# A change to a kernel

A Trainium2 kernel in Tile. Each change is traced through the code before it is run; then its result is given, and at the end why.

## The inputs

From the reference program:

~~~python
kernel_name = 'mk_hybrid_d1_jaxref_r4_5c9068'
~~~

The reference program's inputs, by name, type and shape:

~~~text
L0_attn_a_x: float32 [4, 1024, 256]
L0_attn_a_ln_gamma: float32 [256]
L0_attn_a_ln_beta: float32 [256]
L0_attn_a_w_qkv: float32 [256, 768]
L0_attn_a_b_qkv: float32 [768]
L0_attn_a_w_out: float32 [256, 256]
L0_attn_a_b_out: float32 [256]
L0_attn_b_Wk: float32 [64, 256]
L0_attn_b_Wv: float32 [64, 256]
L0_attn_b_Wq: float32 [64, 256]
L0_attn_b_Wo: float32 [256, 64]
L0_attn_b_ckw: float32 [64, 4]
L0_attn_b_ckb: float32 [64]
L0_attn_b_cvw: float32 [64, 4]
L0_attn_b_cvb: float32 [64]
L0_attn_b_cqw: float32 [64, 4]
L0_attn_b_cqb: float32 [64]
L0_attn_b_mW1: float32 [64, 64]
L0_attn_b_mW2: float32 [64, 64]
L0_attn_b_aW: float32 [64, 256]
L0_attn_b_ab: float32 [64]
L0_attn_b_eW: float32 [64, 256]
L0_attn_b_eb: float32 [64]
L0_attn_b_tW: float32 [64, 256]
L0_attn_b_tb: float32 [64]
L0_attn_b_norm_g: float32 [256]
L0_attn_b_gW: float32 [256, 256]
L0_attn_b_gb: float32 [256]
L0_ffn_weight: float32 [256, 256]
~~~

## The kernel

This version passes the check below. Parts that the changes do not touch are left out, as marked.

~~~python
from collections import deque
from contextlib import ExitStack
import concourse.bass as bass
import concourse.tile as tile
from concourse import mybir
from concourse.masks import make_identity
from concourse._compat import with_exitstack
F32 = mybir.dt.float32
AF = mybir.ActivationFunctionType
ALU = mybir.AluOpType
AX = mybir.AxisListType
PSUM = bass.MemoryType.PSUM
DRAM = bass.MemoryType.DRAM
P = 128
B, S, C = 4, 1024, 256
NT = S // P
H, HD = 16, 16
SL = 32
NG = H // 4
KR = HD + 1
VW = 8 * KR + SL - KR
D = 64
# ... lines 23 to 34 stand in the diff
    drp = ctx.enter_context(tc.tile_pool(name="drp", bufs=2, space=DRAM))
    ident = keep.tile([P, P], F32, name="ident")
    make_identity(nc, ident)
    nhalf = keep.tile([P, 8], F32, name="nhalf")
    G.memset(nhalf, -0.5)
    X = keep.tile([P, B, NT, C], F32, name="X")
    ffn = keep.tile([P, 2, C], F32, name="ffn")
    wo = keep.tile([P, 2, C], F32, name="wo")
    dq = [drk.tile([C, S], F32, name=f"dq{b}") for b in range(B)]
    dk = [drk.tile([C, S], F32, name=f"dk{b}") for b in range(B)]
    dv = [drk.tile([2, P, NT, VW], F32, name=f"dv{b}") for b in range(B)]
    dh = [drk.tile([P, 2, B, P], F32, name=f"dh{c}") for c in range(NT)]
    dzer = drk.tile([NG, N5], F32, name="dzer")
# ... lines 48 to 51 left out
        G.tensor_tensor(out=r[:, :n], in0=t[:, :n], in1=nhalf[:, :n], op=ALU.pow)
# ... lines 53 to 64 left out
    def norm_apply(dst, src, rn, n):
        r, nb = rn
        for i in range(n):
            A.activation(dst[i], src[i], AF.Identity, scale=r[:, i : i + 1], bias=nb[:, i : i + 1])
    def ffn_add(ps, hT):
        for cc in range(2):
            T.matmul(ps, lhsT=hT[:, cc, :], rhs=ffn[:, cc, :], start=cc == 0, stop=cc == 1)
# ... lines 72 to 75 left out
    cst = ctx.enter_context(tc.tile_pool(name="cst2", bufs=1))
    wvk = cst.tile([P, 2, P], F32, name="wvk")
    wqq = cst.tile([P, 2, P], F32, name="wqq")
    wae = cst.tile([P, 2, P], F32, name="wae")
    wt = cst.tile([P, 2, D], F32, name="wt")
    woT = cst.tile([D, C], F32, name="woT")
    gwT = cst.tile([P, 2, C], F32, name="gwT")
    gb_bc = cst.tile([P, C], F32, name="gb_bc")
    cw_vk = cst.tile([P, 5], F32, name="cw_vk")
    cw_qq = cst.tile([P, 5], F32, name="cw_qq")
    b_ae = cst.tile([P, 1], F32, name="b_ae")
    b_t = cst.tile([P, 1], F32, name="b_t")
    off = cst.tile([P, 2], F32, name="off")
    ident4 = cst.tile([P, 4, P], F32, name="ident4")
    oa = cst.tile([D, P], F32, name="oa")
    oe = cst.tile([P, P], F32, name="oe")
# ... lines 92 to 99 stand in the diff
    stp = ctx.enter_context(tc.tile_pool(name="stp", bufs=2))
    xsp = ctx.enter_context(tc.tile_pool(name="xsp", bufs=1))
    def new_state(c):
        s1 = stp.tile([P, B, 2, D], F32, tag="s1", name=f"s1_{c}")
        s2 = stp.tile([P, B, D], F32, tag="s2", name=f"s2_{c}")
        w2 = stp.tile([D, B, D], F32, tag="w2", name=f"w2_{c}")
        return s1, s2, w2
    state = new_state(0)
    slp = ctx.enter_context(tc.tile_pool(name="slp", bufs=1))
# ... lines 109 to 115 stand in the diff
        return pools["m"].tile(shape, F32, tag="m", name=name)
    kslots = [slp.tile([P, S], F32, name=f"kslot{i}") for i in range(5)]
    qslots = [slp.tile([P, N5], F32, name=f"qslot{i}") for i in range(3)]
    ngs = [slp.tile([P, SL], F32, name=f"ng{i}") for i in range(2)]
    def extra(t):
        return t.rearrange("(i r) n -> i r n", r=SL)[:, HD, :]
    units = [
        (k, b, tuple(range(g, g + N5 // w)))
        for k, (t0, w) in enumerate(BLOCKS)
        for b in range(B)
        for g in range(0, NG, N5 // w)
    ]
    U = len(units)
    vals, kS, qS, aS = {}, {}, {}, {}
    k_slot = {}
    for u, (k, b, gs) in enumerate(units):
        for e in range(len(gs)):
            k_slot[u, e] = len(k_slot) % len(kslots)
    def load_keys(u, groups):
        if u >= U:
            return
        k, b, gs = units[u]
        for e in groups:
            if e >= len(gs) or (u, e) in kS:
                continue
            kt = kS[u, e] = kslots[k_slot[u, e]]
            for i in range(4):
                h = 4 * gs[e] + i
                nc.sync.dma_start(kt[SL * i : SL * i + HD, :], dk[b][HD * h : HD * h + HD, :])
    def load_queries(u):
        if u >= U or u in qS:
            return
        k, b, gs = units[u]
        t0, w = BLOCKS[k]
        q = qS[u] = qslots[u % 3]
        nc.sync.dma_start(extra(q), dzer)
        for e, g in enumerate(gs):
            for i in range(4):
                h = 4 * g + i
                nc.sync.dma_start(
                    q[SL * i : SL * i + HD, e * w : (e + 1) * w], dq[b][HD * h : HD * h + HD, t0 : t0 + w]
                )
    def load_values(u):
        k, b, gs = units[u]
# ... lines 160 to 163 left out
    def maxima(u, n, pr):
        k, b, gs = units[u]
# ... lines 166 to 169 left out
        ps = pools["s"].tile([P, 2, N5], F32, tag="s", name=f"mx_{u}_{n}_{pr}")
        for e in range(2):
            o = SL * (2 * pr + e)
            T.matmul(
                ps[:, e, :], lhsT=qS[u][o : o + SL, j * P : (j + 1) * P],
                rhs=kt[o : o + SL, hf * N5 : (hf + 1) * N5], start=True, stop=True,
            )
        V.tensor_reduce(nms[u][:, hf, 2 * pr : 2 * pr + 2, j], ps, AX.X, ALU.max, negate=True)
    def maxima_rows(u):
# ... lines 179 to 187 left out
        for i in range(4):
            nc.sync.dma_start(
                qS[u][SL * i + HD : SL * i + KR, :].rearrange("o (j k r) -> o j k r", k=4, r=SL),
                d[:, 4 * i : 4 * i + 4, :].rearrange("k j r -> j k r").unsqueeze(0),
            )
    pts = {}
    def scores(u, kc, pr):
        k, b, gs = units[u]
        w = BLOCKS[k][1]
        ps = pools["s"].tile([P, 2, N5], F32, tag="s", name=f"sc_{u}_{kc}_{pr}")
        for g in range(len(gs)):
            for e in range(2):
                o = SL * (2 * pr + e)
# ... lines 201 to 204 left out
        pt = pts[u, kc, pr] = ptp.tile([P, 2, N5], F32, tag="pt", name=f"pt_{u}_{kc}_{pr}")
        A.activation(pt, ps, AF.Exp, scale=1.0 / HD**0.5)
    avs = {}
    def weigh(u, kc, parts):
        k, b, gs = units[u]
        if kc == 0 and parts[0] == 0:
            avs[u] = avp.tile([P, N5], F32, tag="av", name=f"av_{u}")
        v = vals[k, b, gs[0] // 2]
        w = N5 // 2
# ... lines 214 to 222 left out
        if kc == NT - 1 and parts[-1] == 1:
            a = pools["a"].tile([P, N5], F32, tag="a", name=f"a_{u}")
            V.tensor_copy(a, avs[u])
            for e, g in enumerate(gs):
                wb = BLOCKS[k][1]
                aS[k, b, g] = a[:, e * wb : (e + 1) * wb]
    xs_of = {}
    def finish(b, t):
        k = max(i for i, (t0, w) in enumerate(BLOCKS) if t0 <= t * P)
        o = t * P - BLOCKS[k][0]
        n = f"{b}_{t}"
        tp = mps([P, H, SL], f"tp_{n}")
        for g in range(NG):
            T.transpose(
                tp[:, 4 * g : 4 * g + 4, :].rearrange("p h s -> p (h s)"), aS[k, b, g][:, o : o + P], ident
# ... lines 238 to 283 stand in the diff
        tps = mps([P, P], f"tps_{n}")
# ... lines 285 to 309 stand in the diff
                    o = (2 * c + b) * P
                    T.matmul(ps[:, c, :, b], lhsT=w[:, o : o + P], rhs=ot, start=True, stop=True)
            c0 = BLOCKS[k][0] // P + h
# ... lines 313 to 319 stand in the diff
        return t
    hids = {}
    def chunk(c, box):
        wk, lp = pools["wk"], pools["lp"]
        full = [P, B, P]
        def work(name):
            return wk.tile(full, F32, tag="w", name=f"{name}_{c}")
        def own(name, shape=full, tag=None):
            return lp.tile(shape, F32, tag=tag or name, name=f"{name}_{c}")
        hidT = hids[c]
        def projected(w, name):
            ps = mps(full, f"{name}_{c}")
# ... lines 332 to 335 left out
        for what, w, cw in (("vk", wvk, cw_vk), ("qq", wqq, cw_qq)):
            ps = projected(w, f"{what}ps")
            r = wk.tile([P, B, P + 3], F32, tag="w", name=f"r{what}_{c}")
# ... lines 339 to 341 left out
                G.tensor_copy(r[:, :, 0:3], carry[what])
            A.copy(r[:, :, 3:], ps)
            carry[what] = small.tile([P, B, 3], F32, tag=f"cy{what}", name=f"cy{what}_{c}", bufs=2)
            G.tensor_copy(carry[what], r[:, :, P : P + 3])
            y = got[what] = own(what)
            A.activation(y, r[:, :, 0:P], AF.Identity, scale=cw[:, 0:1], bias=cw[:, 4:5])
            for j in range(1, 4):
# ... lines 349 to 360 stand in the diff
        nat = own("nat")
        A.copy(nat, ps)
        sq = wk.tile([P, B, D], F32, tag="w", name=f"sqk_{c}")
# ... lines 364 to 370 stand in the diff
        A.activation(oma, pa, AF.Identity, bias=off[:, 0:1])
        pe = mps(full, f"pe_{c}")
        T.matmul(flat(pe), lhsT=oe[D:, :], rhs=flat(sg)[D:, :], start=True, stop=True)
        eta = own("eta", tag="m2")
        A.activation(eta, pe, AF.Identity, bias=off[:, 1:2])
        V.tensor_copy(fe[:, :, 0:1], eta[:, :, 0:1])
        V.tensor_copy(x1[D:, :, 0:1], oma[D:, :, 0:1])
# ... lines 378 to 383 left out
            )
        scan(x1, eta, fe, slice(0, D))
        au1 = own("au1")
        scan(au1, oma, x1)
        au2 = own("au2")
        nc.sync.dma_start(au2[:D], au1[D:])
        nc.sync.dma_start(au2[D:], au1[:D])
# ... lines 391 to 400 stand in the diff
        for b in range(B):
            T.matmul(ps[:, b, :], lhsT=vk[D:, b, :], rhs=qq[D:, b, :], start=True, stop=True)
        kqm = own("kqm")
        V.tensor_mul(kqm, ps, ms)
        G.tensor_mul(qq, qq, au1)
        last = c + 1 == NT
        if not last:
            lT = small.tile([P, B], F32, tag="lT", name=f"lT_{c}")
            G.tensor_copy(lT, ls[:, :, P - 1])
            mT = small.tile([P, B], F32, tag="mT", name=f"mT_{c}")
            G.tensor_copy(mT, ms[:, :, P - 1])
            kl = own("kl")
# ... lines 413 to 432 stand in the diff
            T.matmul(zT[:, b, :], lhsT=s1[D:, b, 0, :], rhs=vk[D:, b, :], start=True, stop=True)
        aT = own("aT", [D, B, P])
        A.activation(aT, zT, AF.Tanh, scale=0.5)
        V.scalar_tensor_tensor(out=aT, in0=aT, scalar=1.0, in1=zT, op0=ALU.add, op1=ALU.mult)
        zn = mps([P, B, D], f"zn_{c}")
        for b in range(B):
            T.matmul(zn[:, b, :], lhsT=vk[D:, b, :], rhs=s1[D:, b, 0, :], start=True, stop=True)
        dra = own("dra", [P, 3, B, D])
        sn = own("sn", [P, B, D])
        A.activation(sn, zn, AF.Tanh, scale=0.5)
        V.scalar_tensor_tensor(out=dra[:, 2], in0=sn, scalar=1.0, in1=zn, op0=ALU.add, op1=ALU.mult)
# ... lines 444 to 451 stand in the diff
        rT = own("rT", [D, B, P], tag="sq")
        V.scalar_tensor_tensor(out=rT, in0=prT, scalar=0.5, in1=vk[:D], op0=ALU.mult, op1=ALU.subtract)
        prn = mps([P, B, D], f"prn_{c}")
        for b in range(B):
            T.matmul(prn[:, b, :], lhsT=aT[:, b, :], rhs=s2[:D, b, :], start=True, stop=True)
# ... lines 457 to 463 stand in the diff
        V.scalar_tensor_tensor(out=dra[:, 0], in0=t1, scalar=1.0, in1=da, op0=ALU.add, op1=ALU.mult)
        sq = own("sq", [P, 3, B, D])
        A.activation(sq, dra, AF.Square)
        ss = small.tile([P, 3, B], F32, tag="ss", name=f"ss_{c}")
        V.tensor_reduce(ss, sq, AX.X, ALU.add)
        n2 = small.tile([P, B], F32, tag="n2", name=f"n2_{c}")
        V.tensor_mul(n2, ss[:, 0, :], kk)
# ... lines 471 to 473 left out
        G.tensor_tensor(out=n2, in0=n2, in1=nhalf[:, :B], op=ALU.pow)
        wt_ = small.tile([P, B], F32, tag="wt", name=f"wt_{c}")
        V.scalar_tensor_tensor(out=wt_, in0=n2, scalar=1.0, in1=thn[:, c, :], op0=ALU.min, op1=ALU.mult)
        dzw = own("dzw", [P, B, 2, D])
        wb = wt_.unsqueeze(2).to_broadcast([P, B, D])
        V.tensor_mul(dzw[:, :, 0, :], dra[:, 0], wb)
        G.tensor_copy(dzw[:, :, 1, :], dzw[:, :, 0, :])
        rw = own("rw", [P, B, D])
        V.tensor_mul(rw, dra[:, 1], wb)
        if not last:
# ... lines 484 to 492 stand in the diff
            for b in range(B):
                T.matmul(p2[:, b, :], lhsT=d2[:, b, :], rhs=s2[:, b, :], start=True, stop=False)
                T.matmul(p2[:, b, :], lhsT=al[:, b, :], rhs=rw[:, b, :], start=False, stop=True)
            A.copy(after[1], p2)
            p1 = mps([P, B, D], f"p1_{c}")
            for b in range(B):
                T.matmul(p1[:, b, :], lhsT=d1[:, b, :], rhs=s1[:, b, 0, :], start=True, stop=False)
# ... lines 500 to 506 stand in the diff
            T.matmul(
                hp_[:, b, :], lhsT=dzw[:, b].rearrange("p e o -> p (e o)"), rhs=kqm[:, b, :], start=False, stop=True
            )
        h = own("h", tag="m1")
        A.activation(h, hp_, AF.Tanh, scale=0.5)
        V.scalar_tensor_tensor(out=h, in0=h, scalar=1.0, in1=hp_, op0=ALU.add, op1=ALU.mult)
        hau = own("hau", tag="m2")
        G.tensor_mul(hau, h, au2)
        if not last:
            pw = mps([D, B, D], f"pw_{c}")
            for b in range(B):
# ... lines 518 to 538 stand in the diff
        o2 = op.tile([P, B, C], F32, tag="o2", name=f"o2_{c}")
        gt = op.tile([P, B, C], F32, tag="gt", name=f"gt_{c}")
        ss = small.tile([P, B], F32, tag="oss", name=f"oss_{c}")
        for b in range(B):
            ps = mps([P, 2, C], f"ops_{c}_{b}")
            T.matmul(ps[:, 0, :], lhsT=ret[:, b, :], rhs=woT, start=True, stop=True)
            for cc in range(2):
                T.matmul(ps[:, 1, :], lhsT=hidT[:, cc, b, :], rhs=gwT[:, cc, :], start=cc == 0, stop=cc == 1)
# ... lines 547 to 553 stand in the diff
                out=gt[:, b, :], in0=o2[:, b, :], scalar=r[:, b : b + 1], in1=gt[:, b, :], op0=ALU.mult, op1=ALU.mult
# ... lines 555 to 579 stand in the diff
            for cc in range(2):
                ps = mps([P, P], f"{name}{cc}")
                T.transpose(ps[:, :rows], src[:rows, cc * P : (cc + 1) * P], ident[:rows, :rows])
                V.tensor_copy(dst[:, cc, :], ps[:, :rows])
        with nc.allow_non_contiguous_dma(reason="small constants"):
            for t, w_, b_, r in (
                (cw_vk, cvw, cvb, slice(0, D)), (cw_vk, ckw, ckb, slice(D, P)),
                (cw_qq, cqw, cqb, slice(0, D)), (cw_qq, cqw, cqb, slice(D, P)),
            ):
                nc.sync.dma_start(t[r, 0:4], w_)
# ... lines 590 to 594 left out
            ng_bc = sp.tile([P, C], F32, name="ng_bc")
            nc.sync.dma_start(ng_bc, row(norm_g))
            nc.sync.dma_start(gb_bc, row(gb))
        G.tensor_mul(gb_bc, gb_bc, ng_bc)
        G.tensor_scalar(b_ae, b_ae, 0.5, None, ALU.mult)
        for n, (dst, lo, hi) in enumerate(((wvk, Wv, Wk), (wqq, Wq, Wq), (wae, aW, eW))):
            t = sp.tile([P, C], F32, tag="nat", name=f"nat{n}")
# ... lines 602 to 612 stand in the diff
        nc.sync.dma_start(gn, gW.rearrange("(oc p) i -> p oc i", p=P))
        for oc in range(2):
            o = slice(oc * P, (oc + 1) * P)
            ps = mps([P, P], f"wops{oc}")
            T.transpose(ps[:D, :], wn[:, oc, :], ident)
            V.tensor_copy(woT[:, o], ps[:D, :])
            for ic in range(2):
# ... lines 620 to 626 stand in the diff
        G.memset(oe, 0.45 / D)
        G.memset(ot, 0.0)
        G.memset(ot[:D, 0:1], 1.0 / D)
        G.memset(ot[D:, 1:2], 1.0 / D)
        G.memset(off[:, 0:1], 0.95)
# ... lines 632 to 646 stand in the diff
        G.memset(m2, 0.0)
        nc.sync.dma_start(m1[:, D:], mW1)
        nc.sync.dma_start(m2[:, :D], mW2)
        s1, s2, w2 = state
        ps1 = mps([P, D], "m1ps")
        T.transpose(ps1, m1, ident[:D, :D])
# ... lines 653 to 665 stand in the diff
            wg = cst1.tile([P, 2, 3 * C], F32, name="wg")
            bqk = cst1.tile([P, 4], F32, name="bqk")
            bo = cst1.tile([P, C], F32, name="bo")
            lnp = s1_.enter_context(tc.tile_pool(name="lnp", bufs=2))
            hTp = s1_.enter_context(tc.tile_pool(name="hTp", bufs=1))
            cmp_ = s1_.enter_context(tc.tile_pool(name="cmp", bufs=4))
            vtp = s1_.enter_context(tc.tile_pool(name="vtp", bufs=1))
            xts = {}
            def load_x(b, hf):
                t = lnp.tile([P, 4, C], F32, tag="x", name=f"x_{b}_{hf}")
                nc.sync.dma_start(t, x[b, hf * N5 : (hf + 1) * N5, :].rearrange("(n p) c -> p n c", p=P))
# ... lines 677 to 680 left out
            zer = lnp.tile([NG, N5], F32, tag="h", name="zer")
# ... lines 682 to 691 left out
            with tc.tile_pool(name="set", bufs=1) as sp, tc.tile_pool(name="setp", bufs=2, space=PSUM) as spp:
                raw = sp.tile([P, 2, 3 * C], F32, name="raw")
                A.dma_start(raw, w_qkv.rearrange("(cc p) n -> p cc n", p=P))
                fw = sp.tile([P, 2, C], F32, name="fw")
# ... lines 696 to 699 left out
                bor = sp.tile([P, C], F32, name="bor")
                with nc.allow_non_contiguous_dma(reason="small constants"):
                    nc.sync.dma_start(gam, ln_gamma.rearrange("(cc p) -> p cc", p=P))
                    nc.sync.dma_start(bet, ln_beta.rearrange("(cc p) -> p cc", p=P))
                    nc.sync.dma_start(bqr, b_qkv[: 2 * C].rearrange("(n p) -> p n", p=P))
                    nc.sync.dma_start(bvT, b_qkv[2 * C :].rearrange("(n p) -> p n", p=P))
                    A.dma_start(bor, row(b_out))
                A.dma_start(wo, w_out.rearrange("(cc p) n -> p cc n", p=P))
                A.dma_start(fw, ffn_w.rearrange("(oc p) i -> p oc i", p=P))
# ... lines 709 to 720 left out
                G.tensor_copy(bvb, bvT.unsqueeze(2).to_broadcast([P, 2, P]))
                ps = spp.tile([P, C], F32, tag="fps", name="bops")
# ... lines 723 to 729 left out
                tot = spp.tile([P, 1], F32, tag="tot", name="tot", bufs=1)
                T.matmul(tot, lhsT=ones, rhs=asum, start=True, stop=True)
                sc = sp.tile([P, 3], F32, name="sc")
                V.tensor_scalar(sc[:, 0:1], tot, 1.0 / (C * C), 1e-5, ALU.mult, ALU.max)
                V.tensor_scalar(sc[:, 1:2], sc[:, 0:1], 0.5, None, ALU.mult)
                V.tensor_scalar(sc[:, 2:3], sc[:, 0:1], -0.5, None, ALU.mult)
                pos = sp.tile([P, 2, C], F32, name="pos")
# ... lines 737 to 739 left out
                for ic in range(2):
                    ps = spp.tile([P, C], F32, tag="fps", name=f"fps{ic}")
                    for oc in range(2):
                        T.transpose(ps[:, oc * P : (oc + 1) * P], pos[:, oc, ic * P : (ic + 1) * P], ident)
# ... lines 744 to 749 left out
            def project(b):
                hT = hTp.tile([P, 2, S], F32, tag="hT", name=f"hT_{b}")
                for hf in range(2):
                    if (b, hf) not in xts:
                        load_x(b, hf)
                    xt = xts[b, hf]
                    h = lnp.tile([P, 4, C], F32, tag="h", name=f"h_{b}_{hf}")
                    st = small.tile([P, 4, 6], F32, tag="ln_st", name=f"st_a{b}{hf}")
                    mv = small.tile([P, 4, 2], F32, tag="ln_mv", name=f"mv_a{b}{hf}")
                    r = small.tile([P, 6, 4], F32, tag="rr", name=f"rr_a{b}{hf}")
                    for i in range(4):
# ... lines 761 to 767 stand in the diff
                    G.tensor_mul(r[:, 2, :], r[:, 2, :], mv[:, :, 1])
                    G.tensor_scalar(r[:, 2, :], r[:, 2, :], EPS_LN, None, ALU.add)
# ... lines 770 to 788 stand in the diff
                    G.tensor_add(Xh, Xh, h)
                for n in (0, 2, 1, 3):
                    dst = (dq if n < 2 else dk)[b][(n % 2) * P : (n % 2) * P + P, :]
                    for hf in range(2):
                        o = slice(hf * N5, (hf + 1) * N5)
                        ps = mps([P, N5], f"cps_{b}_{n}_{hf}")
                        for cc in range(2):
                            T.matmul(
                                ps, lhsT=wg[:, cc, n * P : (n + 1) * P], rhs=hT[:, cc, o], start=cc == 0, stop=cc == 1
                            )
# ... lines 799 to 805 stand in the diff
                    ps = mps([P, 2, C], f"vps_{b}_{i}")
                    for e in range(2):
                        o = (i + e) * P
                        for cc in range(2):
                            T.matmul(
                                ps[:, e, :], lhsT=hT[:, cc, o : o + P], rhs=wg[:, cc, 2 * C :],
                                start=cc == 0, stop=cc == 1,
                            )
                    for e in range(2):
# ... lines 815 to 856 stand in the diff
                pend = None
                if todo:
                    mu, n = todo[0]
                    maxima(mu, n, 1 - pr)
                    if pr == 1:
                        todo.popleft()
                        if n == NT - 1:
                            pend = mu
                if u is not None:
                    scores(u, kc, pr)
                if pend is not None:
                    maxima_rows(pend)
            late = None
            def unit(u, halves):
                nonlocal late
                for kc in range(NT):
                    if kc == 0:
# ... lines 874 to 881 stand in the diff
                            load_values(u + 1)
                    for pr in range(2):
                        half(u, kc, pr)
                        if late is not None:
                            if halves:
                                weigh(*late, (pr,))
                            elif pr == 1:
                                weigh(*late, (0, 1))
                            if pr == 1 and late[1] == NT - 1:
                                ended(late[0])
                        yield pr
                    late = (u, kc)
                    if kc == NT - 2:
                        room_for(u)
            box = {"state": state}
# ... lines 897 to 915 stand in the diff
                pools["m"] = ph.enter_context(tc.tile_pool(name="mps", bufs=1, space=PSUM))
                sp2 = ph.enter_context(tc.tile_pool(name="set2", bufs=1))
                for u in range(2):
                    load_queries(u)
                    load_keys(u, (0,))
                load_values(0)
# ... lines 922 to 970 stand in the diff
_INS = [f'L0_attn_a_{n}' for n in _A] + [f'L0_attn_b_{n}' for n in _B] + ['L0_ffn_weight']
_OUTS = [((B, S, C), 'float32')]
def kernel(**inputs):
    import numpy as _np
    import concourse.bacc as _bacc
    import concourse.tile as _tile
    from concourse import mybir as _mybir
    from concourse.bass_utils import run_bass_kernel_spmd as _run
    nc = _bacc.Bacc("TRN2", target_bir_lowering=False, num_devices=1)
    arrays, args = {}, []
    for name in _INS:
        a = _np.ascontiguousarray(inputs[name])
        arrays[f"in_{name}_dram"] = a
        args.append(nc.dram_tensor(f"in_{name}_dram", a.shape, _mybir.dt.from_np(a.dtype), kind="ExternalInput").ap())
    for i, (shape, dtype) in enumerate(_OUTS):
        dt = _mybir.dt.from_np(_np.dtype(dtype))
        args.append(nc.dram_tensor(f"out_{i}_dram", shape, dt, kind="ExternalOutput").ap())
    with _tile.TileContext(nc) as tc:
        tile_hybrid(tc, *args)
# ... lines 990 to 992 left out
~~~

## The check

Each version is built for the chip and then run in the instruction-level simulator with its race detector on. The run must end, and the outputs must be finite and agree with the reference within bounds. A version can fail by a data race, a semaphore race, a deadlock, NaN or inf, wrong values, a read of memory that it has not written, or a refusal by the build. The simulator fills memory that was never written with NaN and refuses most reads of bytes that still belong to an earlier tile. Tile gives a tile its slot at its first write; tiles of one tag take their slots in the order in which the code first writes them, while other ready work may be reordered; a deadlock over slots is found when the kernel is built.

## Change 1, to the kernel above

~~~diff
--- before.py
+++ after.py
@@ -23,12 +23,22 @@
 N5 = 512
 EPS_LN = 1e-5
 BLOCKS = ((0, 512), (512, 256), (768, 256))
+class Counted:
+    def __init__(self, engine):
+        self.engine, self.columns = engine, 0
+    def matmul(self, out, **kw):
+        self.columns += max(2 * out.free_size(), 240)
+        self.engine.matmul(out, **kw)
+    def transpose(self, out, *args):
+        self.columns += max(2 * out.free_size(), 240)
+        self.engine.transpose(out, *args)
 @with_exitstack
 def tile_hybrid(ctx: ExitStack, tc: tile.TileContext, x, ln_gamma, ln_beta, w_qkv, b_qkv, w_out, b_out,
                 Wk, Wv, Wq, Wo, ckw, ckb, cvw, cvb, cqw, cqb, mW1, mW2, aW, ab, eW, eb, tW, tb,
                 norm_g, gW, gb, ffn_w, out):
     nc = tc.nc
-    V, G, A, T = nc.vector, nc.gpsimd, nc.scalar, nc.tensor
+    V, G, A = nc.vector, nc.gpsimd, nc.scalar
+    T = Counted(nc.tensor)
     keep = ctx.enter_context(tc.tile_pool(name="keep", bufs=1))
     small = ctx.enter_context(tc.tile_pool(name="small", bufs=4))
     drk = ctx.enter_context(tc.tile_pool(name="drk", bufs=1, space=DRAM))
@@ -92,8 +102,6 @@
     ot = cst.tile([P, 2], F32, name="ot")
     j1 = cst.tile([P, P], F32, name="j1")
     j2 = cst.tile([P, P], F32, name="j2")
-    k1 = cst.tile([P, P], F32, name="k1")
-    k2 = cst.tile([P, P], F32, name="k2")
     thn = cst.tile([P, NT, B], F32, name="thn")
     fe = cst.tile([P, B, P], F32, name="fe")
     x1 = cst.tile([P, B, P], F32, name="x1")
@@ -109,7 +117,7 @@
     vp = ctx.enter_context(tc.tile_pool(name="vp", bufs=2))
     ngp = ctx.enter_context(tc.tile_pool(name="ngp", bufs=2))
     ptp = ctx.enter_context(tc.tile_pool(name="ptp", bufs=4))
-    epp = ctx.enter_context(tc.tile_pool(name="epp", bufs=2))
+    epp = ctx.enter_context(tc.tile_pool(name="epp", bufs=1))
     avp = ctx.enter_context(tc.tile_pool(name="avp", bufs=1, space=PSUM))
     pools = {"a": ctx.enter_context(tc.tile_pool(name="asp", bufs=8))}
     def mps(shape, name):
@@ -238,46 +246,44 @@
             )
         rd = small.tile([P, H], F32, tag="rd", name=f"rd_{n}")
         V.reciprocal(rd, tp[:, :, 0])
-        at = epp.tile([P, H, HD], F32, tag="at", name=f"at_{n}")
+        at = epp.tile([P, H, HD], F32, tag=f"at{t % 2}", name=f"at_{n}")
         V.tensor_tensor(out=at, in0=tp[:, :, 1:KR], in1=rd.unsqueeze(2).to_broadcast([P, H, HD]), op=ALU.mult)
-        yield
+        yield 1
         tq = mps([P, 2, P], f"tq_{n}")
         for cc in range(2):
             T.transpose(tq[:, cc, :], at[:, 8 * cc : 8 * cc + 8, :].rearrange("p h d -> p (h d)"), ident)
-        aT = epp.tile([P, 2, P], F32, tag="tT", name=f"aT_{n}")
+        aT = epp.tile([P, 2, P], F32, tag=f"tT{t % 2}", name=f"aT_{n}")
         A.copy(aT, tq)
-        yield
+        yield 1
         po = mps([P, C], f"po_{n}")
         for cc in range(2):
             T.matmul(po, lhsT=aT[:, cc, :], rhs=wo[:, cc, :], start=cc == 0, stop=cc == 1)
         Xi = X[:, b, t, :]
         V.tensor_add(Xi, Xi, po)
         r = norm_stats([Xi], 1, f"c{n}")
-        hn = epp.tile([P, C], F32, tag="hn", name=f"hn_{n}")
+        hn = epp.tile([P, C], F32, tag=f"hn{t % 2}", name=f"hn_{n}")
         norm_apply([hn], [Xi], r, 1)
-        yield
-        yield
+        yield 2
         th = mps([P, 2, P], f"th_{n}")
         for cc in range(2):
             T.transpose(th[:, cc, :], hn[:, cc * P : (cc + 1) * P], ident)
-        hnT = epp.tile([P, 2, P], F32, tag="tT", name=f"hnT_{n}")
+        hnT = epp.tile([P, 2, P], F32, tag=f"tT{t % 2}", name=f"hnT_{n}")
         A.copy(hnT, th)
-        yield
+        yield 1
         pf = mps([P, C], f"pf_{n}")
         ffn_add(pf, hnT)
         V.tensor_add(Xi, Xi, pf)
         r = norm_stats([Xi], 1, f"d{n}")
-        hd = epp.tile([P, C], F32, tag="hn", name=f"hd_{n}")
+        hd = epp.tile([P, C], F32, tag=f"hn{t % 2}", name=f"hd_{n}")
         norm_apply([hd], [Xi], r, 1)
-        yield
-        yield
+        yield 2
         tg = mps([P, 2, P], f"tg_{n}")
         for cc in range(2):
             T.transpose(tg[:, cc, :], hd[:, cc * P : (cc + 1) * P], ident)
-        hdT = epp.tile([P, 2, P], F32, tag="tT", name=f"hdT_{n}")
+        hdT = epp.tile([P, 2, P], F32, tag=f"tT{t % 2}", name=f"hdT_{n}")
         A.copy(hdT, tg)
         nc.sync.dma_start(dh[t][:, :, b, :], hdT)
-        yield
+        yield 1
         if k not in xs_of:
             xs_of[k] = xsp.tile([P, BLOCKS[k][1] // P, 2, P], F32, tag="xs", name=f"xs_{k}")
         hf = slice(D * (b // 2), D * (b // 2) + D)
@@ -285,25 +291,24 @@
         for cc in range(2):
             T.matmul(tps[hf, :], lhsT=wt[:, cc, :], rhs=hdT[:, cc, :], start=cc == 0, stop=cc == 1)
         A.activation(xs_of[k][hf, o // P, b % 2, :], tps[hf, :], AF.Identity, bias=b_t[hf])
-        yield
+        yield 1
     carry = {}
     def theta(k):
         xs = xs_of.pop(k)
         n = BLOCKS[k][1] // P
         for h in range(0, n, 2):
             xh = xs[:, h : h + 2].rearrange("p c b t -> p (c b t)")
-            u = pools["th"].tile([P, N5], F32, tag="u", name=f"u_{k}_{h}")
+            u = pools["wk"].tile([P, N5], F32, tag="w", name=f"u_{k}_{h}")
             V.scalar_tensor_tensor(out=u, in0=xh, scalar=-1.0, in1=xh, op0=ALU.mult, op1=ALU.min)
             A.activation(u, u, AF.Exp)
-            w = pools["th"].tile([P, N5], F32, tag="w", name=f"w_{k}_{h}")
+            w = pools["wk"].tile([P, N5], F32, tag="w", name=f"w_{k}_{h}")
             V.tensor_scalar(w, u, 1.0, None, ALU.add)
-            yield
+            yield 1
             V.scalar_tensor_tensor(out=u, in0=w, scalar=-1.0, in1=u, op0=ALU.add, op1=ALU.subtract)
             A.activation(w, w, AF.Ln)
             G.tensor_sub(w, w, u)
             V.scalar_tensor_tensor(out=w, in0=xh, scalar=0.0, in1=w, op0=ALU.max, op1=ALU.add)
-            yield
-            yield
+            yield 2
             ps = mps([P, 2, 2, 2], f"thp_{k}_{h}")
             for c in range(2):
                 for b in range(2):
@@ -313,7 +318,7 @@
             V.tensor_scalar(
                 thn[:, c0 : c0 + 2, :], ps.rearrange("p c h b -> p c (h b)"), -0.01, None, ALU.mult
             )
-            yield
+            yield 1
     def load_hid(c):
         t = pools["hid"].tile([P, 2, B, P], F32, tag="hid", name=f"hid_{c}")
         nc.sync.dma_start(t, dh[c])
@@ -349,12 +354,12 @@
                 V.scalar_tensor_tensor(
                     out=y, in0=r[:, :, j : j + P], scalar=cw[:, j : j + 1], in1=y, op0=ALU.mult, op1=ALU.add
                 )
-            yield
+            yield 1
         vk, qq = got["vk"], got["qq"]
         ps = projected(wae, "aeps")
         sg = work("sg")
         A.activation(sg, ps, AF.Tanh, bias=b_ae, scale=0.5)
-        yield
+        yield 1
         ps = mps(full, f"natp_{c}")
         for b in range(B):
             T.transpose(ps[:, b, :], vk[:, b, :], ident)
@@ -364,7 +369,7 @@
         G.tensor_mul(sq, nat[:, :, D:], nat[:, :, D:])
         kk = small.tile([P, B], F32, tag="kk", name=f"kk_{c}")
         V.tensor_reduce(kk, sq, AX.X, ALU.add)
-        yield
+        yield 1
         pa = mps(full, f"pa_{c}")
         T.matmul(flat(pa), lhsT=oa, rhs=flat(sg)[:D, :], start=True, stop=True)
         oma = own("oma", tag="m1")
@@ -391,10 +396,10 @@
         el = small.tile([P, B], F32, tag="el", name=f"el_{c}")
         with nc.allow_non_contiguous_dma(reason="a column"):
             nc.sync.dma_start(el[D:, :], x1[:D, :, P - 1])
-        yield
+        yield 1
         ls = work("ls")
         scan(ls, eta, ident4)
-        yield
+        yield 1
         ms = own("ms")
         scan(ms, oma, ls)
         ps = mps(full, f"kqp_{c}")
@@ -413,20 +418,16 @@
             for t, o in ((lT, 0), (mT, D)):
                 G.tensor_mul(kl[:, :, o : o + D], nat[:, :, D:], t.unsqueeze(2).to_broadcast([P, B, D]))
             ds = []
-            for name, j, au, k, xe in (
-                ("d1", j1, au1, k1, x1[:, :, P - 1 : P]), ("d2", j2, au2, k2, el.unsqueeze(2))
-            ):
+            for name, j, au, xe in (("d1", j1, au1, x1[:, :, P - 1 : P]), ("d2", j2, au2, el.unsqueeze(2))):
                 d = own(name)
                 t = work(f"{name}t")
                 h = slice(0, D) if name == "d1" else slice(D, P)
                 G.tensor_mul(d, j.unsqueeze(1).to_broadcast(full), au[:, :, P - 1 : P].to_broadcast(full))
-                G.tensor_mul(
-                    t[h], k.unsqueeze(1).to_broadcast(full)[h], xe[h].to_broadcast([D, B, P])
-                )
+                G.tensor_mul(t[h], ident.unsqueeze(1).to_broadcast(full)[h], xe[h].to_broadcast([D, B, P]))
                 G.tensor_add(d[h], d[h], t[h])
                 ds.append(d)
             d1, d2 = ds
-        yield
+        yield 1
         s1, s2, w2 = box["state"]
         zT = mps([D, B, P], f"zT_{c}")
         for b in range(B):
@@ -444,8 +445,7 @@
         t1 = own("t1", [P, B, D])
         V.scalar_tensor_tensor(out=t1, in0=sn, scalar=-1.0, in1=dra[:, 2], op0=ALU.add, op1=ALU.mult)
         V.scalar_tensor_tensor(out=t1, in0=t1, scalar=-0.5, in1=sn, op0=ALU.mult, op1=ALU.add)
-        yield
-        yield
+        yield 2
         prT = mps([D, B, P], f"prT_{c}")
         for b in range(B):
             T.matmul(prT[:, b, :], lhsT=s2[:D, b, :], rhs=aT[:, b, :], start=True, stop=True)
@@ -457,7 +457,7 @@
         V.scalar_tensor_tensor(
             out=dra[:, 1], in0=prn, scalar=0.5, in1=nat[:, :, :D], op0=ALU.mult, op1=ALU.subtract
         )
-        yield
+        yield 1
         da = mps([P, B, D], f"da_{c}")
         for b in range(B):
             T.matmul(da[:, b, :], lhsT=rT[:, b, :], rhs=w2[:, b, :], start=True, stop=True)
@@ -484,9 +484,7 @@
             al = work("al")
             for t, o in ((mT, 0), (lT, D)):
                 G.tensor_mul(al[:, :, o : o + D], dra[:, 2], t.unsqueeze(2).to_broadcast([P, B, D]))
-        yield
-        yield
-        yield
+        yield 3
         if not last:
             after = new_state(c + 1)
             p2 = mps([P, B, D], f"p2_{c}")
@@ -500,7 +498,7 @@
                 T.matmul(p1[:, b, :], lhsT=kl[:, b, :], rhs=dzw[:, b, 0, :], start=False, stop=True)
             V.tensor_copy(after[0][:, :, 0, :], p1)
             A.copy(after[0][:, :, 1, :], p1)
-            yield
+            yield 1
         hp_ = mps(full, f"hp_{c}")
         for b in range(B):
             T.matmul(hp_[:, b, :], lhsT=s1[:, b].rearrange("p e o -> p (e o)"), rhs=qq[:, b, :], start=True, stop=False)
@@ -518,21 +516,20 @@
                 T.transpose(pw[:, b, :], after[1][:D, b, :], ident[:D, :D])
             A.copy(after[2], pw)
             box["state"] = after
-        yield
-        yield
+        yield 2
         ah = mps(full, f"ah_{c}")
         for b in range(B):
             T.matmul(ah[:, b, :], lhsT=aT[:, b, :], rhs=h[:D, b, :], start=True, stop=True)
         ahm = work("ahm")
         V.tensor_mul(ahm, ah, ms)
-        yield
+        yield 1
         rp = mps([D, B, P], f"rp_{c}")
         for b in range(B):
             T.matmul(rp[:, b, :], lhsT=s2[:, b, :], rhs=hau[:, b, :], start=True, stop=False)
             T.matmul(rp[:, b, :], lhsT=rw[:, b, :], rhs=ahm[:, b, :], start=False, stop=True)
         ret = box["ret", c] = pools["op"].tile([D, B, P], F32, tag="ret", name=f"ret_{c}")
         A.activation(ret, rp, AF.Copy, scale=0.5)
-        yield
+        yield 1
     def output(c, box):
         op = pools["op"]
         ret, hidT = box.pop(("ret", c)), hids.pop(c)
@@ -547,7 +544,7 @@
             A.copy(o2[:, b, :], ps[:, 0, :])
             V.tensor_add(gt[:, b, :], ps[:, 1, :], gb_bc)
             A.activation(ps[:, 0, :], o2[:, b, :], AF.Square, accum_out=ss[:, b : b + 1])
-            yield
+            yield 1
         r = rsqrt(ss, B, 1.0 / C, 1e-6, f"o{c}")
         for b in range(B):
             V.scalar_tensor_tensor(
@@ -555,25 +552,22 @@
             )
         Xc = X[:, :, c, :]
         G.tensor_add(Xc, Xc, gt)
-        yield
-        yield
+        yield 2
         xb = [X[:, b, c, :] for b in range(B)]
         rn = norm_stats(xb, B, f"e{c}")
         norm_apply([o2[:, b, :] for b in range(B)], xb, rn, B)
-        yield
-        yield
-        yield
+        yield 3
         for b in range(B):
             ps = mps([P, 2, P], f"oth_{c}_{b}")
             for cc in range(2):
                 T.transpose(ps[:, cc, :], o2[:, b, cc * P : (cc + 1) * P], ident)
-            hT = epp.tile([P, 2, P], F32, tag="tT", name=f"ohT_{c}_{b}")
+            hT = op.tile([P, 2, P], F32, tag="hT", name=f"ohT_{c}_{b}", bufs=2)
             A.copy(hT, ps)
-            yield
+            yield 1
             pf = mps([P, C], f"opf_{c}_{b}")
             ffn_add(pf, hT)
             V.tensor_add(gt[:, b, :], X[:, b, c, :], pf)
-            yield
+            yield 1
         nc.sync.dma_start(out[:, c * P : (c + 1) * P, :].rearrange("b p c -> p b c"), gt)
     def memory_setup(sp):
         def transposed(dst, src, rows, name):
@@ -602,11 +596,11 @@
             nc.sync.dma_start(t[:D, :], lo)
             nc.sync.dma_start(t[D:, :], hi)
             transposed(dst, t, P, f"wps{n}")
-            yield
+            yield 1
         tn = sp.tile([D, C], F32, tag="nat", name="tn")
         nc.sync.dma_start(tn, tW)
         transposed(wt, tn, D, "wpst")
-        yield
+        yield 1
         wn = sp.tile([P, 2, D], F32, name="wn")
         nc.sync.dma_start(wn, Wo.rearrange("(oc p) i -> p oc i", p=P))
         gn = sp.tile([P, 2, C], F32, name="gn")
@@ -620,7 +614,7 @@
                 ps = mps([P, P], f"gwps{oc}{ic}")
                 T.transpose(ps, gn[:, oc, ic * P : (ic + 1) * P], ident)
                 V.tensor_tensor(out=gwT[:, ic, o], in0=ps, in1=ng_bc[:, o], op=ALU.mult)
-            yield
+            yield 1
         for i in range(4):
             G.tensor_copy(ident4[:, i, :], ident)
         G.memset(oa, -0.05 / D)
@@ -632,15 +626,13 @@
         G.memset(off[:, 1:2], 0.5)
         G.memset(fe, 0.0)
         G.memset(x1, 0.0)
-        for t in (j1, j2, k1, k2):
+        for t in (j1, j2):
             G.memset(t, 0.0)
         V.tensor_copy(j1[:D, D:], ident[:D, :D])
         V.tensor_copy(j1[D:, D:], ident[D:, D:])
         V.tensor_copy(j2[:D, :D], ident[:D, :D])
         V.tensor_copy(j2[D:, :D], ident[D:, D:])
-        V.tensor_copy(k1[:D, :D], ident[:D, :D])
-        V.tensor_copy(k2[D:, D:], ident[D:, D:])
-        yield
+        yield 1
         m1 = sp.tile([D, P], F32, name="m1")
         m2 = sp.tile([D, P], F32, name="m2")
         G.memset(m1, 0.0)
@@ -653,13 +645,13 @@
         for b in range(B):
             for e in range(2):
                 V.tensor_copy(s1[:, b, e, :], ps1)
-        yield
+        yield 1
         ps2 = mps([P, D], "m2ps")
         T.transpose(ps2, m2, ident[:D, :D])
         for b in range(B):
             V.tensor_copy(s2[:, b, :], ps2)
             G.tensor_copy(w2[:, b, :], m2[:, :D])
-        yield
+        yield 1
     with tc.manual_schedule(engines={mybir.EngineType.PE}):
         with ExitStack() as s1_:
             cst1 = s1_.enter_context(tc.tile_pool(name="cst1", bufs=1))
@@ -761,7 +753,7 @@
                         V.bn_stats(st[:, i, :], xt[:, i, :])
                         V.bn_aggr(mv[:, i, :], st[:, i, :])
                         if i % 2:
-                            yield
+                            yield 1
                     V.tensor_scalar(r[:, 0, :], mv[:, :, 1], EPS_LN, None, ALU.add)
                     G.tensor_tensor(out=r[:, 1, :], in0=r[:, 0, :], in1=nhalf[:, :4], op=ALU.pow)
                     G.tensor_mul(r[:, 2, :], r[:, 1, :], r[:, 1, :])
@@ -770,19 +762,19 @@
                     G.tensor_tensor(out=r[:, 3, :], in0=r[:, 2, :], in1=nhalf[:, :4], op=ALU.pow)
                     G.tensor_mul(r[:, 4, :], r[:, 1, :], r[:, 3, :])
                     G.tensor_mul(r[:, 5, :], r[:, 2, :], r[:, 3, :])
-                    yield
+                    yield 1
                     for i in range(4):
                         V.tensor_scalar(
                             h[:, i, :], xt[:, i, :], mv[:, i, 0:1], r[:, 4, i : i + 1], ALU.subtract, ALU.mult
                         )
                         if i % 2:
-                            yield
+                            yield 1
                     for cc in range(2):
                         ps = mps([P, N5], f"hps_{b}_{hf}_{cc}")
                         for i in range(4):
                             T.transpose(ps[:, i * P : (i + 1) * P], h[:, i, cc * P : (cc + 1) * P], ident)
                         A.copy(hT[:, cc, hf * N5 : (hf + 1) * N5], ps)
-                        yield
+                        yield 1
                     Xh = X[:, b, 4 * hf : 4 * hf + 4, :]
                     G.tensor_add(Xh, xt, bo.unsqueeze(1).to_broadcast([P, 4, C]))
                     G.tensor_mul(h, h, r[:, 5, :].unsqueeze(2).to_broadcast([P, 4, C]))
@@ -799,7 +791,7 @@
                         c = cmp_.tile([P, N5], F32, tag="c", name=f"c_{b}_{n}_{hf}")
                         A.activation(c, ps, AF.Identity, bias=bqk[:, n : n + 1])
                         nc.sync.dma_start(dst[:, o], c)
-                        yield
+                        yield 1
                 v = vtile
                 vh = v[:, :, :, : 8 * KR].rearrange("p g t (h d) -> p g t h d", d=KR)
                 for i in range(0, NT, 2):
@@ -815,42 +807,53 @@
                         V.tensor_copy(
                             vh[:, :, i + e, :, 1:], ps[:, e, :].rearrange("p (g h d) -> p g h d", g=2, d=HD)
                         )
-                    yield
+                    yield 1
                 for g in range(2):
                     nc.sync.dma_start(dv[b][g], v[:, g])
             with tc.tile_pool(name="mp0", bufs=6, space=PSUM) as mp0:
                 pools["m"] = mp0
                 for _ in project(0):
                     pass
-            queue = deque()
-            soon, outs = deque(), deque()
-            left = {}
-            batch_no = {}
-            def run(gens):
-                while gens:
-                    if next(gens[0], 0) is None:
-                        return True
-                    gens.popleft()
-                return False
-            def run_finish(first=0):
-                while len(queue) > first:
-                    n, k, g = queue[first]
-                    if next(g, 0) is None:
-                        return True
-                    del queue[first]
-                    left[k] -= 1
-                return False
+            lanes = {"memory": [], "outputs": [], "before": [], "even": [], "odd": []}
+            at = {"half": 0, "due": 0.0}
+            left = [B * (w // P) for t0, w in BLOCKS]
+            def start(lane, gen, key=None):
+                lanes[lane].append([gen, at["half"], key])
+            def piece(lane):
+                w = lanes[lane][0]
+                gap = next(w[0], None)
+                if gap is None:
+                    lanes[lane].pop(0)
+                else:
+                    w[1] = at["half"] + gap
+            def beside(columns, most=99):
+                at["half"] += 1
+                at["due"] = min(at["due"] + columns, 2.5 * columns)
+                for lane in lanes:
+                    while lanes[lane] and lanes[lane][0][1] <= at["half"] and most > 0:
+                        if at["due"] <= 0 and lane != "memory":
+                            break
+                        c = T.columns
+                        piece(lane)
+                        at["due"] -= T.columns - c
+                        most -= T.columns > c
+            def through(lane, first=lambda key: True):
+                while lanes[lane] and first(lanes[lane][0][2]):
+                    piece(lane)
             def ended(u):
                 k, b, gs = units[u]
+                def tile_of(t):
+                    yield from finish(b, t)
+                    left[k] -= 1
                 if gs[-1] == NG - 1:
                     t0, w = BLOCKS[k]
                     for t in range(t0 // P, (t0 + w) // P):
-                        queue.append((u, k, finish(b, t)))
+                        start(("even", "odd")[t % 2], tile_of(t), u)
             def room_for(u):
-                while queue and queue[0][0] < u - 7:
-                    run_finish()
-            for k, (t0, w) in enumerate(BLOCKS):
-                left[k] = B * (w // P)
+                if u >= 8:
+                    last = max(v for v in range(U) if units[v][:2] == units[u - 8][:2])
+                    for lane in ("even", "odd"):
+                        through(lane, lambda key: key <= last)
             todo = deque((u, n) for u in range(U) for n in range(NT))
             LEAD = 3
             def half(u, kc, pr):
@@ -874,8 +877,7 @@
                         load_keys(u + 1, range(1, 4))
                     if kc == 1:
                         if u + 2 < U and units[u + 2][0] == 0 and units[u + 2][1] != units[u + 1][1]:
-                            while run(soon):
-                                pass
+                            through("before")
                         load_queries(u + 2)
                         load_keys(u + 2, (0,))
                         if u + 1 < U:
@@ -897,19 +899,16 @@
             def memory():
                 for k, (t0, w) in enumerate(BLOCKS):
                     while left[k]:
-                        yield False
+                        yield 1
                     c0, c1 = t0 // P, (t0 + w) // P
                     hids[c0] = load_hid(c0)
-                    for _ in theta(k):
-                        yield True
+                    yield from theta(k)
                     for c in range(c0, c1):
-                        while run(outs):
-                            pass
+                        through("outputs")
                         if c + 1 < c1:
                             hids[c + 1] = load_hid(c + 1)
-                        for _ in chunk(c, box):
-                            yield True
-                        outs.append(output(c, box))
+                        yield from chunk(c, box)
+                        start("outputs", output(c, box))
             n0 = sum(1 for k, _, _ in units if k == 0)
             with ExitStack() as ph:
                 pools["s"] = ph.enter_context(tc.tile_pool(name="sps", bufs=3, space=PSUM))
@@ -922,49 +921,33 @@
                 for _ in range(NT + LEAD):
                     half(None, None, 0)
                     half(None, None, 1)
-                others = deque([memory_setup(sp2)])
                 for u in range(n0):
                     if units[u][2][0] == 0 and units[u][1] + 1 < B:
-                        soon.append(project(units[u][1] + 1))
+                        start("before", project(units[u][1] + 1))
+                        if u == 0:
+                            start("before", memory_setup(sp2))
                     for pr in unit(u, True):
-                        run(soon) or run(others) or run_finish()
-                while run(others):
-                    pass
+                        beside(700, 1)
+                through("before")
         with ExitStack() as ph:
             pools["wk"] = ph.enter_context(tc.tile_pool(name="wk", bufs=3))
             pools["lp"] = ph.enter_context(tc.tile_pool(name="lp", bufs=1))
             pools["op"] = ph.enter_context(tc.tile_pool(name="op", bufs=1))
-            pools["th"] = ph.enter_context(tc.tile_pool(name="th", bufs=1))
             pools["hid"] = ph.enter_context(tc.tile_pool(name="hidp", bufs=2))
-            mem = memory()
+            start("memory", memory())
             with tc.tile_pool(name="sps2", bufs=2, space=PSUM) as sps, tc.tile_pool(
                 name="mps2", bufs=3, space=PSUM
             ) as mp2:
                 pools["s"], pools["m"] = sps, mp2
-                busy = False
                 for u in range(n0, U):
-                    for pr in unit(u, False):
-                        if pr == 0 or not busy:
-                            busy = next(mem, False)
-                        if pr == 0 and run(outs):
-                            continue
-                        run_finish()
-                        if not busy:
-                            run_finish(1)
+                    for pr in unit(u, True):
+                        beside(1200)
                 weigh(*late, (0, 1))
                 ended(late[0])
             with tc.tile_pool(name="mps3", bufs=7, space=PSUM) as mp3:
                 pools["m"] = mp3
-                while left[len(BLOCKS) - 1]:
-                    run_finish()
-                    run_finish(1)
-                    run(outs)
-                    next(mem, None)
-                more = True
-                while more or outs:
-                    if more:
-                        more = next(mem, None) is not None
-                    run(outs)
+                while any(lanes.values()):
+                    beside(2000)
 _A = ['x', 'ln_gamma', 'ln_beta', 'w_qkv', 'b_qkv', 'w_out', 'b_out']
 _B = ['Wk', 'Wv', 'Wq', 'Wo', 'ckw', 'ckb', 'cvw', 'cvb', 'cqw', 'cqb', 'mW1', 'mW2', 'aW', 'ab', 'eW', 'eb', 'tW', 'tb',
       'norm_g', 'gW', 'gb']
~~~

### Trace

1. Hunks in order.
 - `Counted` wraps `nc.tensor`; `T` counts `max(2 * out.free_size(), 240)` per call.
 - `k1`, `k2` are dropped from `cst`.
 - `epp` goes from 2 to 1 buf; tags become `at0/1`, `tT0/1`, `hn0/1` by `t % 2`.
 - Every yield carries a number; double yields become `yield 2`, triple become `yield 3`.
 - `theta` takes `u`, `w` from `pools["wk"]` tag `w`; pool `th` goes.
 - `d1t`/`d2t` read `ident`.
 - Output's `hT` moves to `op` with `bufs=2`.
 - `queue`, `soon`, `outs`, `others` become five lanes with a column budget; `room_for` drains by group.
 - The second phase uses `unit(u, True)`; the tail loop is `while any(lanes.values())`.

2. `Counted`. The visible calls are `T.matmul(ps, lhsT=..., rhs=..., start=..., stop=...)` and `T.transpose(out, in, ident)`; both fit the signatures and pass arguments on unchanged. `free_size` is called on tiles and on views alike. Tiles elsewhere answer view methods directly (`wt_.unsqueeze(2)`, `ps.rearrange`), so one attribute surface serves both. Whether the method exists is not shown; this remains as residual doubt. The counts steer only program order.

3. `ident` for `k1`/`k2`. Old `k1[:D]` held identity in columns 0..63 and zeros in 64..127, which is `ident[:D]`. Old `k2[D:]` held zeros, then identity in columns 64..127, which is `ident[D:]`. The reads are `[h]` with h = :D for d1 and D: for d2, so the values are the same. `ident` lies in SBUF, legal for GpSimd.

4. `epp` tags. Can two finishes share a slot while both are live? `ended` puts tile t into `("even", "odd")[t % 2]`, and `piece` advances only `lanes[lane][0]`, so one finish per parity is open at a time. Within it `aT`, `hnT`, `hdT` share `tT0`: `aT` is last read by the `po` matmul, traced before `th` and `hnT`; `hdT` by the `tps` matmul and the DMA, traced before the next tile's `aT`. Bytes: 6 tags x 1 KiB against 3 tags x 2 x 1 KiB, equal. `k1`, `k2` free 1 KiB, `th` frees 4 KiB, and output's `hT` adds 2 KiB: a net drop.

5. `theta` in `wk`, 3 slots. For k=0, h=0 takes u0, w0; h=2 takes u2, then w2 needs u0, last read by `G.tensor_sub(w, w, u)` in h=0's second piece, already traced. `theta` and `chunk` run in sequence in `memory`, so no `wk` tile of a chunk is open beside it. A tile of 512 columns is below `[P, B, P+3]`, so the slot does not grow.

6. Lane protocol. All printed yields give at least 1, so `next(w[0], None)` is None only at the end. A lane head is ready again at `half + gap`, so `beside` cannot spin. `memory` calls `through("outputs")`, a different generator, so no generator is re-entered. `tile_of` closes over `b`, `k` of its own `ended` call, and t is a parameter.

7. `before` lane. project(1) and `memory_setup` start at u=0, project(2) at 4, project(3) at 8. `through("before")` fires at kc=1 of u=2, 6, 10, before `load_queries(u + 2)` and `load_keys(u + 2, (0,))`, so the DRAM writes of `dq`, `dk` for b=1,2,3 are traced before their reads. A final `through("before")` ends before `set2` and `cst1` close. State and constants are thus written before `memory()` starts.

8. `asp`, 8 bufs. Can a_u block on a_{u-8}? At u=8, `units[0]` is (0,0), `last` is 3; ended(3) ran in unit 4, and both lanes drain keys <= 3 at kc=6, while a_8 is written in unit 9. At u=24, last=17; at u=31, last=23. Every transpose reading a_{u-8} therefore precedes in PE order. The old test drained only keys below u-7, so this is stricter.

9. PSUM `m` tiles. First phase: 6 + 1 + 1 banks; second: 4 + 3 + 1; third: 7 + 1. Each visible piece evacuates its `mps` tile before yielding, so interleaving lanes with one `m` slot holds nothing across a yield. A DVE or ACT read finishing frees the slot without later PE work.

10. `xsp`, one buf. Could finishes of block 2 fill the `m` slots while `xs_1` awaits `theta(1)`? A `tps` whose activation waits for `xs_2` holds one of 3 slots. Phase-two halves are numbered from 0. Block 0 finishes near half 20, `theta(0)` runs to about 28, and four chunks of 18 halves run unthrottled to about 101. Their columns, with outputs, exceed 1200 per half, so `due` goes deeply negative and the parity lanes stall until about 143, apart from `room_for`. Block 1 tiles then finish near 180 to 190.

11. Continuing: each lane holds block 1 tiles ahead of block 2 tiles, so only the lane that finishes early can run ahead. Even may place t=6, b=0 (available at 161) at its `tps` near 178; its next, b=1, becomes available at 193 and reaches `tps` at about 201. Odd gets the rest of the budget, and all of it while even is empty, so `theta(1)` comes near 190. One slot, at most two, would be held, never three. By then chunks 0..3 are traced, so nothing else stands between. `xs_1` needs all of `theta(0)`: k=1 tiles begin at 33 at the earliest and reach `tps` at 41, after 28.

12. `unit(u, True)` in phase two. `weigh(*late, (0,))` then `(1,)` keeps the order part 0, part 1 per kc, so the accumulation order in the `av` bank matches `(0, 1)`. `ptp`: late's two tiles plus the current two make 4, equal to bufs. `ended` still follows pr == 1. The body of `weigh` is partly left out, but phase one already calls it this way.

13. `output` and `chunk`. `through("outputs")` precedes each chunk, so `ret`, `o2`, `gt`, `hid` (2 bufs) are read before reuse. The tail: `due` regains 2000 per half, `left[2]` falls to 0, then `theta(2)`, chunks 6 and 7, and the last output; all lists empty.

14. Weighing. No certain fault was found. The riskiest new ordering is `xs_2` against `theta(1)` with three `m` slots, closed by lane order and the group key in `room_for`; the doubts are the budget estimate and `free_size`. The forecast is a pass.

Verdict before the run: it passes the check (chance of passing: 85 in 100).

### Result

The version passed the check.

## Why change 1 passed

A near version deadlocked:

~~~text
DeadlockException: Deadlock detected!
Tile a_24_9624 (needed by I-9625, InstTensorCopy from kernel.py::233) is waiting for a slot of tag 'a' of pool 'asp' (bufs=8); all of that tag's slots are held by a_16_6200, a_17_6588, a_18_7172, a_19_7738, a_20_8198, a_21_8773, a_22_9063, a_23_9335.
Tile v_27_10156 (needed by I-10157, InstDMACopy from kernel.py::170) is waiting for a slot of tag 'v' of pool 'vp' (bufs=2); all of that tag's slots are held by v_25_9350, v_26_9646.
Tile av_25_9659 (needed by I-9660, InstMatmult from kernel.py::31) is waiting for a slot of tag 'av' of pool 'avp' (bufs=1); all of that tag's slots are held by av_24_9363.
[cut]
~~~

From that version to this one:

~~~diff
--- before.py
+++ after.py
@@ -851,6 +851,8 @@
                         start(("even", "odd")[t % 2], tile_of(t), u)
             def room_for(u):
-                for lane in ("even", "odd"):
-                    through(lane, lambda key: key < u - 7)
+                if u >= 8:
+                    last = max(v for v in range(U) if units[v][:2] == units[u - 8][:2])
+                    for lane in ("even", "odd"):
+                        through(lane, lambda key: key <= last)
             todo = deque((u, n) for u in range(U) for n in range(NT))
             LEAD = 3
~~~

The easiest break was tag `a` of `asp`, with 8 bufs: `a_u` takes the slot of `a_{u-8}`, whose transposes must already stand in the PE program. PE order is the traced order under `tc.manual_schedule`.

A finish is keyed by its group's last unit, because `ended` starts tiles only when `gs[-1] == NG - 1`. Units 16 and 17 form the group (k=1, b=0), so the tiles that read `a_16` carry key 17.

The near version's `key < u - 7` at u=24 means key < 17, which leaves them out. The column budget could hold them back too: `memory` spends without limit, while the other lanes stop at `at["due"] <= 0`. Its message lists `a_16` among the eight holders that block `a_24`, and `av_25` waits for `av_24`, which the blocked copy still has to read. The transposes of `a_16` likely sit behind `av_25`'s matmul on PE.

The present `last` for u=24 is 17, and `key <= last` traces them at `kc == NT - 2` of unit 24, before `weigh` writes `a_24` in unit 25.

The original kernel had the same bound, but it called `run_finish()` without a budget, which likely kept the queue ahead. The rule is in the code, and the message confirms it.

On a chip. No chip run of this version is shown, and a pass in the simulator leaves that open.

The trace in hindsight. Step 8 decided it: recounting gives `last` 3 at u=8, 17 at u=24 and 23 at u=31, and each drain precedes the write of `a_u`, which falls in unit u+1 or, for u=31, in the `weigh(*late, (0, 1))` after the last unit. It also saw that the old bound was weaker. No step's conclusion is false, though step 6's "All printed yields give at least 1" overlooks `yield pr` in `unit`, which gives 0 but is never put in a lane.

Steps 10 and 11 rest on budget estimates, some over left-out pieces, so "One slot, at most two" is a guess. The pass shows only that no deadlock arose there. Step 14 ranks that `xs` order as riskiest, while the near version failed at the `asp` order of step 8; the group key closes the latter and does not by itself place `theta(1)`.

The pass settles the doubt about `free_size`.

To carry over. When a work budget may delay readers of a ring of slots on an engine kept in program order, check that the forced drain names the readers by the key they were queued under; here that is the group's last unit, which can lie later than the unit whose slot is reused.
